# Splitting the build of the second routed row payload between ScalarE and VectorE in the attention/routing pipeline

A Trainium2 kernel in raw Bass, reviewed for correctness before it was run.

## The reference

~~~python
import numpy as np
import jax
import jax.numpy as jnp
def _softmax(x, axis=-1):
    return jax.nn.softmax(x, axis=axis)
def _gelu(x):
    return jax.nn.gelu(x, approximate=True)
def _silu(x):
    return jax.nn.silu(x)
def _sigmoid(x):
    return jax.nn.sigmoid(x)
def _layernorm(x, axis=-1, eps=1e-05):
    m = jnp.mean(x, axis=axis, keepdims=True)
    v = jnp.var(x, axis=axis, keepdims=True)
    return (x - m) / jnp.sqrt(v + eps)
def _scatter_add(tgt, idx, src, axis=0):
    return tgt.at[idx].add(src)
def _segment_sum(src, seg, n):
    return jax.ops.segment_sum(src, seg, n)
kernel_name = 'mk_adj_ffn_d1_adj_r2_bff4db'
def setup_inputs(seed: int=0):
    np.random.seed(seed)
    _w = jnp.asarray
    def _rec_inputs():
        import jax
        import jax.numpy as jnp
        _gk = jax.random.key(seed)
        x = -0.0002928 + 1 * jax.random.normal(jax.random.fold_in(_gk, 1), (64, 128, 128), jnp.float32)
        _w = (1.0 + jnp.arange(128, dtype=jnp.float32)) ** (-0.5)
        _w = _w / _w.mean()
        _pij = jnp.clip(0.03125 * _w[:, None] * _w[None, :], 0.0, 1.0)
        _a = jax.random.uniform(jax.random.fold_in(_gk, 2), (64, 128, 128)) < _pij
        adj = _a.astype(jnp.int32)
        return (x, adj)
    x, adj = _rec_inputs()
    def _L0_gnn_setup():
        import jax, jax.numpy as jnp
        import numpy as np
        ALPHA = 0.2
        NEG_BIG = -9000000000000000.0
        key = jax.random.key(seed)
        k1, k2, k3, k4 = jax.random.split(key, 4)
        B, N, Fin, Fout = (8, 1024, 128, 128)
        h = jax.random.normal(k1, (B, N, Fin), dtype=jnp.float32)
        adj = jax.random.randint(k2, (B, N, N), 0, 2, dtype=jnp.int32)
        gain = 1.414
        limW = gain * np.sqrt(6.0 / (Fin + Fout))
        W = jax.random.uniform(k3, (Fin, Fout), dtype=jnp.float32, minval=-limW, maxval=limW)
        lima = gain * np.sqrt(6.0 / (2 * Fout + 1))
        a = jax.random.uniform(k4, (2 * Fout, 1), dtype=jnp.float32, minval=-lima, maxval=lima)
        return {'h': h, 'adj': adj, 'W': W, 'a': a}
    _L0_gnn_all = _L0_gnn_setup()
    _L0_gnn_in = {k: v for k, v in _L0_gnn_all.items() if k in ('W', 'a')}
    del _L0_gnn_all
    def _L0_ffn_setup():
        import jax, jax.numpy as jnp
        import numpy as np
        D_MODEL = 128
        N_EXPERTS = 16
        HIDDEN = 256
        SCALE = 0.02
        key = jax.random.key(seed)
        ks = jax.random.split(key, 5)
        x = jax.random.normal(ks[0], (4, 4096, D_MODEL), dtype=jnp.float32)
        gate_w = jax.random.normal(ks[1], (D_MODEL, N_EXPERTS), dtype=jnp.float32) * SCALE
        gate_b = jnp.zeros((N_EXPERTS,), dtype=jnp.float32)
        w1 = jax.random.normal(ks[2], (N_EXPERTS, D_MODEL, HIDDEN), dtype=jnp.float32) * SCALE
        w2 = jax.random.normal(ks[3], (N_EXPERTS, D_MODEL, HIDDEN), dtype=jnp.float32) * SCALE
        w3 = jax.random.normal(ks[4], (N_EXPERTS, HIDDEN, D_MODEL), dtype=jnp.float32) * SCALE
        return {'x': x, 'gate_w': gate_w, 'gate_b': gate_b, 'w1': w1, 'w2': w2, 'w3': w3}
    _L0_ffn_all = _L0_ffn_setup()
    _L0_ffn_in = {k: v for k, v in _L0_ffn_all.items() if k in ('gate_w', 'gate_b', 'w1', 'w2', 'w3')}
    del _L0_ffn_all
    return {'x': x, 'adj': adj, 'L0_gnn_W': _L0_gnn_in['W'], 'L0_gnn_a': _L0_gnn_in['a'], 'L0_ffn_gate_w': _L0_ffn_in['gate_w'], 'L0_ffn_gate_b': _L0_ffn_in['gate_b'], 'L0_ffn_w1': _L0_ffn_in['w1'], 'L0_ffn_w2': _L0_ffn_in['w2'], 'L0_ffn_w3': _L0_ffn_in['w3']}
def reference(x, adj, L0_gnn_W, L0_gnn_a, L0_ffn_gate_w, L0_ffn_gate_b, L0_ffn_w1, L0_ffn_w2, L0_ffn_w3):
    import jax
    import jax.numpy as jnp
    def _L0_gnn_ref(h, adj, W, a):
        import jax, jax.numpy as jnp
        import numpy as np
        ALPHA = 0.2
        NEG_BIG = -9000000000000000.0
        Wh = jnp.matmul(h, W)
        Fout = W.shape[1]
        a1 = a[:Fout, 0]
        a2 = a[Fout:, 0]
        s1 = jnp.einsum('bnf,f->bn', Wh, a1)
        s2 = jnp.einsum('bnf,f->bn', Wh, a2)
        e = jax.nn.leaky_relu(s1[:, :, None] + s2[:, None, :], negative_slope=ALPHA)
        masked = jnp.where(adj > 0, e, jnp.full_like(e, NEG_BIG))
        attention = jax.nn.softmax(masked, axis=2)
        h_prime = jnp.matmul(attention, Wh)
        return jax.nn.elu(h_prime)
    def _L0_ffn_ref(x, gate_w, gate_b, w1, w2, w3):
        import jax, jax.numpy as jnp
        import numpy as np
        D_MODEL = 128
        N_EXPERTS = 16
        HIDDEN = 256
        SCALE = 0.02
        n_experts = w1.shape[0]
        logits = jnp.einsum('bsd,de->bse', x, gate_w) + gate_b
        probs = jax.nn.softmax(logits, axis=-1)
        top_probs, top_idx = jax.lax.top_k(probs, 2)
        top_probs = top_probs / jnp.sum(top_probs, axis=-1, keepdims=True)
        dispatch = jnp.sum(jax.nn.one_hot(top_idx, n_experts, dtype=x.dtype) * top_probs[..., None], axis=-2)
        h1 = jnp.einsum('bsd,edh->bseh', x, w1)
        h2 = jnp.einsum('bsd,edh->bseh', x, w2)
        hidden = jax.nn.silu(h1) * h2
        expert_out = jnp.einsum('bseh,eho->bseo', hidden, w3)
        return jnp.einsum('bseo,bse->bso', expert_out, dispatch)
    x = x + _L0_gnn_ref(_layernorm(x, axis=-1), adj, L0_gnn_W, L0_gnn_a)
    x = x + _L0_ffn_ref(_layernorm(x, axis=-1), L0_ffn_gate_w, L0_ffn_gate_b, L0_ffn_w1, L0_ffn_w2, L0_ffn_w3)
    return x
_drawn_inputs = setup_inputs
def setup_inputs(seed=0):
    import zlib
    import numpy as np
    out = dict(_drawn_inputs(seed))
    spreads = {'L0_ffn_gate_b': (0.0, 0.8)}
    factors = {'L0_ffn_gate_w': 8.0, 'L0_ffn_w1': 8.0, 'L0_ffn_w2': 8.0, 'L0_ffn_w3': 8.0}
    for name, (base, spread) in spreads.items():
        noise = np.random.default_rng([zlib.crc32(name.encode()), seed]).standard_normal(out[name].shape)
        drawn = base * np.exp(spread * noise) if base else spread * noise
        out[name] = jnp.asarray(drawn.astype(out[name].dtype))
    for name, factor in factors.items():
        out[name] = (out[name] * factor).astype(out[name].dtype)
    return out
~~~

## The kernel before

This version passed the check below.

Parts that the change does not touch are left out, as marked.

~~~python
from contextlib import ExitStack
import concourse.bass as bass
from concourse import mybir
F32 = mybir.dt.float32
F32R = mybir.dt.float32r
F16 = mybir.dt.float16
BF16 = mybir.dt.bfloat16
I32 = mybir.dt.int32
U32 = mybir.dt.uint32
ALU = mybir.AluOpType
ACT = mybir.ActivationFunctionType
AX_X = mybir.AxisListType.X
P = 128
EPS = 1e-5
ALPHA = 0.2
NEG_BIG = -9000000000000000.0
def gnn_moe_kernel(nc, x, adj, gnn_w, gnn_a, gate_w, gate_b, w1, w2, w3, out):
    B, N, D = x.shape
    E, _, H = w1.shape
    assert N == P and D == P and H == 2 * P and E == 16
    Q = 4
    GROUPS = B // Q
    TOKENS = B * N
    K = 2
    REGION = TOKENS + P
    assert REGION % P == 0
    NOWHERE = K * TOKENS
    ROW = D + 4
    U = 12
    TILES = -(-(K * TOKENS // P + E - 1) // U) * U
    COUNT_BASE = REGION // P
    rows_dram = nc.dram_tensor("dispatched_rows", [E * REGION + P, ROW], F32).ap()
    result_dram = nc.dram_tensor("expert_results", [K * TOKENS, D], F32).ap()
    ctx = ExitStack()
    with ctx:
        def sb(name, shape, dt):
            return ctx.enter_context(nc.sbuf_tensor(name, shape, dt))
        def sem(name):
            return ctx.enter_context(nc.semaphore(name))
        bank = [ctx.enter_context(nc.psum_tensor(f"bank{i}", [P, 512], F32)) for i in range(8)]
# ... lines 41 to 43 left out
        W = 4 * H
# ... lines 45 to 52 left out
        expert_no = sb("expert_no", [P, E], F32)
        dest_all = sb("dest_all", [P, K, B], I32)
        eps_col = sb("eps_col", [P, 1], F32)
        zero_rows = sb("zero_rows", [P, ROW], F32)
# ... lines 57 to 64 left out
        bias_row = sb("bias_row", [1, Q, E], F32)
        adj_s = sb("adj_s", [P, 2, Q * N], I32)
        mask = sb("mask", [P, 2, Q * N], BF16)
        x_stats = sb("x_stats", [P, Q, 6], F32)
# ... lines 69 to 88 left out
        pre = sb("pre", [P, Q * D], F32)
        pay = sb("pay", [P, 2, K, Q, ROW], F32)
        h2T = sb("h2T", [P, Q * N], F32)
        logits = sb("logits", [P, Q, E], F32)
# ... lines 93 to 100 left out
        pos_f = sb("pos_f", [P, K, Q], F32)
        pos = sb("pos", [P, 2, K, Q], I32)
        gate = sb("gate", [P, K, B], F32)
        exp_gap = sb("exp_gap", [P, B], F32)
        gden = sb("gden", [P, B], F32)
        end_f = sb("end_f", [P, E], F32)
        end_i = sb("end_i", [P, E], I32)
        cnt_i = sb("cnt_i", [P, E], I32)
        ntile_i = sb("ntile_i", [P, E], I32)
        ntile_f = sb("ntile_f", [P, E], F32)
        ones_e = sb("ones_e", [P, E], F32)
# ... lines 112 to 117 left out
        tab3 = sb("tab3", [P, 2, U], F32)
        table_e = sb("table_e", [U, P], I32)
        table_r = sb("table_r", [U, P], I32)
        rows = sb("rows", [P, U, ROW], F32)
        xT_hi = sb("xT_hi", [P, 2, P], F32R)
# ... lines 123 to 127 left out
        S = 4
        assert S * K * Q * D == E * 2 * D
        res = w3s[:, :].rearrange("p (s k n) -> p s k n", s=S, k=K)
        X_STARTS = [0, 1, 3]
        X_COUNTS = [1, 2, GROUPS - 3]
# ... lines 133 to 137 left out
        w3_in = sem("w3_in")
        scattered = [[sem(f"scattered{i}_{k}") for k in range(K)] for i in range(2)]
        filled = sem("filled")
        rows_in = [sem(f"rows_in{i}") for i in range(U)]
# ... lines 142 to 170 left out
        x2_done = sem("x2_done")
        pay0_done = sem("pay0_done")
        pay1_done = sem("pay1_done")
        h2T_done = sem("h2T_done")
        h2T_copied = sem("h2T_copied")
# ... lines 176 to 218 left out
        def wait(eng, s, value):
            if not isinstance(value, int) or value > 0:
                eng.wait_ge(s, value)
        def wait_apart(eng, *counts):
            counts = [(s, n if isinstance(n, int) else eng.to_reg(n)) for s, n in counts]
            eng.wait_ge(pool_const, 2)
            for s, n in counts:
                wait(eng, s, n)
        def valid(n, end):
            return not isinstance(n, int) or 0 <= n < end
        def iterations(eng, body):
            for it in range(-2, 4):
# ... lines 231 to 248 left out
        def tile_at(trip, j, ahead):
            trip, j = trip + (j + ahead) // U, (j + ahead) % U
            return trip * U + j, trip, j
        def slot_sent(g, slot):
            return 8 * Q * (g - slot)
        def cols(t, g, n=Q * D):
            return t[:, bass.ds(g * n, n)]
        def fill_up(eng, first, end):
            ends = [eng.alloc_register(f"end{e}") for e in range(first, end)]
            eng.wait_ge(end_done, 1)
            eng.reg_load(ends, end_i[0:1, first:end])
            for reg in ends:
                row = eng.snap(reg, donate=True, min_val=0, max_val=E * REGION - P)
                eng.dma_start(rows_dram[bass.ds(row, P), :], zero_rows[:, :]).then_inc(filled, 16)
        block = ctx.enter_context(nc.Block())
        @block.sync
        def _(sp):
# ... lines 266 to 270 left out
            def load_weights(e, slot):
                wait(sp, w12_lo_done, e - 1)
                for w, column in ((w1, 0), (w2, H)):
                    sp.dma_start(w12[:, slot, column:column + H],
                                 w[bass.ds(e, 1), :, :].rearrange("e d h -> (e d) h")).then_inc(w12_in[slot], 16)
                sp.dma_start(w3s[:, bass.ds(e * (2 * D), 2 * D)].rearrange("p (c d) -> p c d", c=2),
                             w3[bass.ds(e, 1), :, :].rearrange("e (c p) d -> p (e c) d", c=2)).then_inc(w3_in, 16)
            def load_adj(g, slot):
                wait(sp, mask_done, g - 1)
                sp.dma_start(adj_s[:, slot, :].rearrange("p (q m) -> p q m", q=Q),
                             adj_v[:, bass.ds(g * Q, Q), :]).then_inc(adj_in[slot], 16)
            load_x(0)
            sp.dma_start(gw[:, :], gnn_w).then_inc(gnn_in, 16)
# ... lines 284 to 304 left out
            fill_up(sp, 0, E // 2)
            for s in scattered[0] + scattered[1]:
                sp.wait_ge(s, 16 * Q * GROUPS // 2)
            sp.wait_ge(filled, 16 * (E + 1))
            sp.wait_ge(table_done, 1)
            def load_rows(trip, j):
                first = sp.value_load(table_r[j:j + 1, bass.ds(trip, 1)], min_val=0, max_val=E * REGION)
                wait(sp, y_out[j], trip * 16)
                sp.dma_start(rows[:, j, :], rows_dram[bass.ds(first, P), :]).then_inc(rows_in[j], 16)
            for j in range(U):
                load_rows(0, j)
# ... lines 316 to 321 left out
            def load_res(g, s):
                wait(sp, sum_done, g - S + 1)
                for k in range(K):
                    sp.dma_start(res[:, s, k, :].rearrange("p (q d) -> p q d", q=Q),
                                 res_v[:, k, bass.ds(g * Q, Q), :]).then_inc(res_in[s], 16)
            for s in range(S):
                load_res(s, s)
# ... lines 329 to 333 left out
        def _(pool):
# ... lines 335 to 344 left out
            nc.gpsimd.iota(tile_no[:, :], [[1, U]], base=0, channel_multiplier=U,
                           allow_small_or_imprecise_dtypes=True)
            nc.gpsimd.iota(dest_all[:, :, :], [[TOKENS, K], [N, B]], base=0, channel_multiplier=1)
            nc.gpsimd.iota(count[:, :], [[COUNT_BASE, E]], base=0, channel_multiplier=0,
                           allow_small_or_imprecise_dtypes=True).then_inc(pool_const, 1)
            def scatter(g, slot):
                wait_apart(pool, (pos_done, g + 1),
                           (pay1_done, g + 1))
                for k in range(K):
                    for q in range(Q):
                        nc.gpsimd.indirect_dma_start(
                            out=rows_dram, out_offset=bass.IndirectOffsetOnAxis(
                                ap=pos[:, slot, k, q:q + 1].bitcast(U32), axis=0),
                            in_=pay[:, slot, k, q, :], in_offset=None,
                        ).then_inc(scattered[slot][k], 16)
            with pool.Fori(0, GROUPS // 2) as pair:
                scatter(pair * 2, 0)
                scatter(pair * 2 + 1, 1)
            def send_y(trip, j):
                wait_apart(pool, (y_copied, trip * U + (j + 1)))
                nc.gpsimd.indirect_dma_start(
                    out=result_dram, out_offset=bass.IndirectOffsetOnAxis(
                        ap=rows[:, j, D:D + 1].bitcast(U32), axis=0),
                    in_=y[:, j, :], in_offset=None, bounds_check=NOWHERE - 1, oob_is_err=False,
# ... lines 369 to 378 left out
        def _(pe):
# ... lines 380 to 388 left out
            def body(it, s):
# ... lines 390 to 406 left out
                if valid(g, GROUPS):
                    pe.wait_ge(pay0_done, g + 1)
                    wait(pe, h2T_copied, g)
                    for q in range(Q):
                        last = nc.tensor.transpose(h2T_ps[:, q * N:(q + 1) * N], pay[:, 1 - s, 0, q, 0:D], ident[:, :])
                    last.then_inc(h2T_done, 1)
                g = it
# ... lines 414 to 434 left out
                if valid(g, GROUPS):
                    if isinstance(g, int) and g == 0:
                        pe.wait_ge(gate_in, 16 * (1 + Q))
                    pe.wait_ge(h2T_copied, g + 1)
# ... lines 439 to 478 left out
            def load_expert(trip, j):
                pe.reg_load(expert_reg[j], table_e[j:j + 1, bass.ds(trip, 1)])
            def read_expert(j):
                expert[j] = pe.snap(expert_reg[j], min_val=0, max_val=E - 1)
            load_expert(0, 0)
            def tile(trip, j):
# ... lines 485 to 489 left out
                if valid(n, TILES):
                    if j < 3:
                        read_expert(m)
                    w = w3s[:, bass.ds(expert[m] * (2 * D), 2 * D)]
                    pe.wait_ge(hidT_copied, n + 1)
                    wait(pe, y_copied, n - 1)
                    for c in range(2):
                        last = nc.tensor.matmul(y_ps[m % 2][:, 0:D], hidT[:, m % 2, c * P:(c + 1) * P],
                                                w[:, c * D:(c + 1) * D], start=(c == 0), stop=(c == 1))
                    last.then_inc(y_done, 1)
                n, tr, m = tile_at(trip, j, -1)
                if valid(n, TILES):
                    pe.wait_ge(hid_done, n + 1)
                    for c in range(2):
                        last = nc.tensor.transpose(gT_ps[m % 2][:, c * P:(c + 1) * P],
                                                   hid[:, m % 2, c * P:(c + 1) * P], ident[:, :])
                    last.then_inc(hidT_done, 1)
                n, tr, m = tile_at(trip, j, 1)
                if valid(n, TILES):
                    read_expert(m)
                    w = w12_split[:, bass.ds(expert[m] * W, W)]
                    pe.wait_ge(xT_lo_done, n + 1)
                    for k, (rows_part, w_part) in enumerate(((xT_hi, 0), (xT_lo, 0), (xT_hi, 2 * H))):
                        last = nc.tensor.matmul(mlp_ps[m % 2][:, :], rows_part[:, m % 2, :], w[:, w_part:w_part + 2 * H],
                                                start=(k == 0), stop=(k == 2))
                    last.then_inc(mlp_done, 1)
                n, tr, m = tile_at(trip, j, 2)
                if valid(n, TILES) and not (isinstance(n, int) and n == 0):
                    load_expert(tr, m)
            tiles(pe, tile)
        @block.scalar
        def _(act):
            nc.scalar.preload_act_table_set("natural_log_exp_and_others")
            act.wait_ge(gwT_done, 1)
            nc.scalar.activation(gwT[:, :], hT_ps[:, 0:P], ACT.Copy).then_inc(gwT_copied, 1)
            act.wait_ge(wa_done, 1)
            nc.scalar.activation(wa_rep[:, :, :], z_ps[:, 0:2 * P], ACT.Copy).then_inc(wa_copied, 1)
            def body(it, s):
                g = it
                if valid(g, GROUPS):
                    act.wait_ge(hT_done, g + 1)
                    wait(act, wh_done, g)
                    nc.scalar.activation(hT[:, :], hT_ps[:, :], ACT.Copy).then_inc(hT_copied, 1)
                g = it - 1
                if valid(g, GROUPS):
                    act.wait_ge(e_done, g + 1)
                    wait(act, pT_done, g)
                    for q in range(Q):
                        last = nc.scalar.activation(prob[:, q * N:(q + 1) * N], neg_e[:, q * N:(q + 1) * N], ACT.Exp,
                                                    bias=neg_max[:, 1 - s, q:q + 1], scale=-1.0,
                                                    accum_out=row_sum[:, 1 - s, q:q + 1])
                    last.then_inc(prob_done, 1)
                g = it - 2
                if valid(g, GROUPS):
                    act.wait_ge(v_done, g + 1)
                    wait(act, x2_done, g)
                    nc.scalar.activation(exp_v[:, :], v1m[:, :], ACT.Exp, bias=ones_e[:, 0:1]).then_inc(exp_done, 1)
                g = it - 3
                if valid(g, GROUPS):
                    act.wait_ge(h2T_done, g + 1)
                    wait(act, logit_done, g)
                    nc.scalar.activation(h2T[:, :], h2T_ps[:, :], ACT.Copy).then_inc(h2T_copied, 1)
                g = it + 1
                if valid(g, GROUPS):
                    wait_apart(act, (rstd_done, g + 1),
                               (hT_done, g))
                    for q in range(Q):
                        last = nc.scalar.activation(h[:, q * D:(q + 1) * D], x_all[:, bass.ds(g * (Q * D) + q * D, D)],
                                                    ACT.Identity, bias=shift[:, Q + q:Q + q + 1],
                                                    scale=rstd[:, Q + q:Q + q + 1])
                    last.then_inc(h_done, 1)
                g = it - 1
                if valid(g, GROUPS):
                    act.wait_ge(pT_done, g + 1)
                    wait(act, o_done, g)
                    nc.scalar.activation(probT[:, :], pT_ps[:, :], ACT.Copy).then_inc(pT_copied, 1)
                g = it
                if valid(g, GROUPS):
                    act.wait_ge(z_done, g + 1)
                    wait(act, e_done, g)
                    nc.scalar.activation(relu_z[:, :], z_ps[:, :], ACT.Relu, scale=1 / ALPHA - 1).then_inc(relu_done, 1)
                if valid(it + 2, GROUPS) or valid(it - 2, GROUPS):
                    act.wait_ge(stats_done, it + 3)
                    nc.scalar.activation(lnv[:, :], mv[:, :, 1], ACT.Ln, bias=eps_col[:, 0:1]).then_inc(ln_done, 1)
                    act.wait_ge(ln_done, it + 3)
                    nc.scalar.activation(rs0[:, :], lnv[:, :], ACT.Exp, scale=-0.5).then_inc(rs_done, 1)
                e = it - 1
                if valid(e, E):
                    wait_apart(act, (w12_in[1 - s], (e - (1 - s)) * 16 + 32))
                    nc.scalar.activation(w12_split[:, bass.ds(e * W, 2 * H)], w12[:, 1 - s, :], ACT.Copy).then_inc(w12_hi_done, 1)
                g = it
                if valid(g, GROUPS):
                    act.wait_ge(wh_done, g + 1)
                    wait(act, o_done, g - 1)
                    nc.scalar.activation(wh[:, s, :], wh_ps[:, :], ACT.Copy, bias=-1.0).then_inc(wh_copied, 1)
                g = it - 2
                if valid(g, GROUPS):
                    counts = [(rstd_done, g + 5)]
                    if not isinstance(g, int) or g >= 2:
                        counts += [(scattered[s][0], slot_sent(g, s))]
                    wait_apart(act, *counts)
                    for q in range(Q):
                        last = nc.scalar.activation(pay[:, s, 0, q, 0:D], x_all[:, bass.ds(g * (Q * D) + q * D, D)],
                                                    ACT.Identity, bias=shift[:, q:q + 1], scale=rstd[:, q:q + 1])
                    last.then_inc(pay0_done, 1)
            iterations(act, body)
            act.wait_ge(gap_done, GROUPS)
            nc.scalar.activation(exp_gap[:, :], gap[:, :], ACT.Exp).then_inc(gap_exp, 1)
            fill_up(act, E // 2, E)
            nc.scalar.preload_act_table_set("silu_and_others")
            def tile(trip, j):
                n, tr, m = tile_at(trip, j, 0)
                if valid(n, TILES):
                    act.wait_ge(mlp_done, n + 1)
                    wait(act, hid_done, n - 1)
                    nc.scalar.activation(silu[:, m % 2, :], mlp_ps[m % 2][:, 0:H], ACT.Silu).then_inc(silu_done, 1)
                n, tr, m = tile_at(trip, j, 2)
                if valid(n, TILES):
                    act.wait_ge(xT_done, n + 1)
                    wait(act, mlp_done, n - 1)
                    nc.scalar.activation(xT_hi[:, m % 2, :], xT_ps[m % 2][:, 0:P], ACT.Copy).then_inc(xT_hi_done, 1)
                n, tr, m = tile_at(trip, j, -2)
                if valid(n, TILES):
                    act.wait_ge(y_done, n + 1)
                    wait(act, y_out[m], tr * 16)
                    nc.scalar.activation(y[:, m, :], y_ps[m % 2][:, 0:D], ACT.Copy).then_inc(y_copied, 1)
            tiles(act, tile)
            out_v = out.rearrange("b n f -> n b f")
            with act.Fori(0, GROUPS) as g:
                act.wait_ge(sum_done, g + 1)
                act.dma_start(out_v[:, bass.ds(g * Q, Q), :],
                              cols(x_all, g).rearrange("p (q f) -> p q f", q=Q)).then_inc(out_done, 16)
        @block.vector
        def _(dve):
            nc.vector.memset(eps_col[:, :], EPS)
            nc.vector.memset(ones_row[:, :], 1.0)
            nc.vector.memset(ones_e[:, :], 1.0)
            nc.vector.memset(mv[:, :, :], 1.0)
            nc.vector.memset(pay[:, :, :, :, D + 1:ROW], 0.0)
            nc.vector.memset(zero_rows[:, 0:D], 0.0)
            nc.vector.memset(zero_rows[:, D:ROW].bitcast(I32), NOWHERE).then_inc(dve_const, 1)
            dve.wait_ge(pool_const, 2)
            nc.vector.tensor_copy(ident_b[:, :], ident[:, :])
            nc.vector.tensor_scalar(region_no[:, :], expert_no[:, :], float(REGION), None, ALU.mult)
            dve.wait_ge(gnn_in, 32)
            for k in range(2):
                last = nc.vector.tensor_copy(a_rep[:, k, :], a_col[:, k:k + 1].to_broadcast([P, P]))
            last.then_inc(a_spread, 1)
            def body(it, s):
                newton = valid(it + 2, GROUPS) or valid(it - 2, GROUPS)
                n = it + 2
                if valid(n, GROUPS):
                    for part, start in enumerate(X_STARTS):
                        if isinstance(n, int) and n == start:
                            dve.wait_ge(x_in[part], 16 * X_COUNTS[part])
                    wait_apart(dve, (stats_done, n))
                    for q in range(Q):
                        last = nc.vector.bn_stats(x_stats[:, q, :], x_all[:, bass.ds(n * (Q * D) + q * D, D)])
                    last.then_inc(x_stats_done, 1)
                g = it - 2
                if valid(g, GROUPS):
                    xg = cols(x_all, g)
                    dve.wait_ge(prob_done, g + 1)
                    nc.vector.reciprocal(inv_sum[:, :], row_sum[:, s, :]).then_inc(inv_done, 1)
                    dve.wait_ge(o_done, g + 1)
                    dve.wait_ge(inv_done, g + 1)
                    wait(dve, exp_done, g)
                    nc.vector.tensor_tensor(v1m[:, :].rearrange("p (q d) -> p q d", q=Q),
                                            o_ps[:, :].rearrange("p (q d) -> p q d", q=Q),
                                            inv_sum[:, :].unsqueeze(2).to_broadcast([P, Q, D]),
                                            ALU.mult).then_inc(v_done, 1)
                m = it + 1
                if valid(m, GROUPS):
                    dve.wait_ge(adj_in[1 - s], (m - (1 - s)) * 8 + 16)
                    wait(dve, z_done, m - 1)
                    nc.vector.tensor_scalar(mask[:, 1 - s, :], adj_s[:, 1 - s, :], 0, NEG_BIG, ALU.is_le, ALU.mult)\
                        .then_inc(mask_done, 1)
                if valid(g, GROUPS):
                    dve.wait_ge(v_done, g + 1)
                    nc.vector.scalar_tensor_tensor(pre[:, :], v1m[:, :], -1.0, xg, ALU.max, ALU.add).then_inc(pre_done, 1)
                g = it - 3
                if valid(g, GROUPS):
                    counts = [(pay0_done, g + 1)]
                    if not isinstance(g, int) or g >= 2:
                        counts += [(scattered[1 - s][1], slot_sent(g, 1 - s))]
                    wait_apart(dve, *counts)
                    nc.vector.tensor_copy(pay[:, 1 - s, 1, :, 0:D], pay[:, 1 - s, 0, :, 0:D])
                    nc.vector.tensor_copy(pay[:, 1 - s, :, :, D].bitcast(I32), dest_all[:, :, bass.ds(g * Q, Q)])\
                        .then_inc(pay1_done, 1)
                g = it - 2
                if valid(g, GROUPS):
                    dve.wait_ge(exp_done, g + 1)
                    dve.wait_ge(pre_done, g + 1)
                    nc.vector.scalar_tensor_tensor(xg, exp_v[:, :], 1.0, pre[:, :], ALU.min, ALU.add)\
                        .then_inc(x2_done, 1)
                if valid(g, GROUPS):
                    wait_apart(dve, (x2_done, g + 1))
                    for q in range(Q):
                        last = nc.vector.bn_stats(x2_stats[:, q, :], x_all[:, bass.ds(g * (Q * D) + q * D, D)])
                    last.then_inc(x2_stats_done, 1)
                if valid(n, GROUPS):
                    wait_apart(dve, (x_stats_done, n + 1),
                               (rstd_done, n))
                    for q in range(Q):
                        last = nc.vector.bn_aggr(mv[:, Q + q, :], x_stats[:, q, :])
                    if not valid(g, GROUPS):
                        last.then_inc(stats_done, 1)
                if valid(g, GROUPS):
                    wait_apart(dve, (x2_stats_done, g + 1),
                               (rstd_done, it + 2))
                    for q in range(Q):
                        last = nc.vector.bn_aggr(mv[:, q, :], x2_stats[:, q, :])
                    last.then_inc(stats_done, 1)
                g = it - 3
                if valid(g, GROUPS):
                    dve.wait_ge(logit_done, g + 1)
                    nc.vector.tensor_copy(logits[:, :, :], logit_ps[:, 0:Q * E]).then_inc(logit_copied, 1)
                    wait_apart(dve, (logit_copied, g + 1))
                    for q in range(Q):
                        last = nc.vector.max(top[:, q, :], logits[:, q, :])
                    last.then_inc(top_done, 1)
                    wait_apart(dve, (top_done, g + 1))
                    for q in range(Q):
                        last = nc.vector.max_index(top_i[:, q, :], top[:, q, :], logits[:, q, :])
                    last.then_inc(top_i_done, 1)
                if newton:
                    dve.wait_ge(rs_done, it + 3)
                    nc.vector.scalar_tensor_tensor(rs1[:, :], mv[:, :, 1], EPS, rs0[:, :], ALU.add, ALU.mult)\
                        .then_inc(rs1_done, 1)
                if valid(g, GROUPS):
                    dve.wait_ge(top_i_done, g + 1)
                    nc.vector.tensor_tensor(
                        chosen[:, :, :, :],
                        expert_no[:, :].unsqueeze(1).unsqueeze(1).to_broadcast([P, K, Q, E]),
                        top_i[:, :, 0:K].rearrange("p q k -> p k q").unsqueeze(3).to_broadcast([P, K, Q, E]),
                        ALU.is_equal).then_inc(each_chosen, 1)
                if newton:
                    dve.wait_ge(rs1_done, it + 3)
                    nc.vector.scalar_tensor_tensor(rs2[:, :], rs1[:, :], -0.5, rs0[:, :], ALU.mult, ALU.mult)\
                        .then_inc(rs2_done, 1)
                if valid(g, GROUPS):
                    nc.vector.tensor_tensor(gap[:, bass.ds(g * Q, Q)], top[:, :, 1], top[:, :, 0], ALU.subtract)\
                        .then_inc(gap_done, 1)
                if newton:
                    dve.wait_ge(rs2_done, it + 3)
                    wait(dve, pay0_done, it - 2)
                    if valid(it + 1, GROUPS):
                        wait(dve, h_done, it + 2)
                    nc.vector.scalar_tensor_tensor(rstd[:, :], rs2[:, :], 1.5, rs0[:, :], ALU.add, ALU.mult)\
                        .then_inc(r_done, 1)
                if valid(g, GROUPS):
                    dve.wait_ge(each_chosen, g + 1)
                    wait(dve, rank_done, g)
                    nc.vector.tensor_tensor(chosen_h[:, :, :], chosen[:, 0, :, :], chosen[:, 1, :, :], ALU.add)\
                        .then_inc(chosen_done, 1)
                if newton:
                    dve.wait_ge(r_done, it + 3)
                    nc.vector.scalar_tensor_tensor(shift[:, :], mv[:, :, 0], -1.0, rstd[:, :], ALU.mult, ALU.mult)\
                        .then_inc(rstd_done, 1)
                if valid(g, GROUPS):
                    dve.wait_ge(chosen_done, g + 1)
                    nc.vector.tensor_reduce(group_n[:, :], chosen_h[:, :, :].rearrange("p q e -> p e q"),
                                            AX_X, ALU.add).then_inc(group_n_done, 1)
                g = it
                if valid(g, GROUPS):
                    wait_apart(dve, (relu_done, g + 1),
                               (prob_done, g))
                    for q in range(Q):
                        last = nc.vector.tensor_tensor_reduce(
                            neg_e[:, q * N:(q + 1) * N], z_ps[:, q * N:(q + 1) * N], relu_z[:, q * N:(q + 1) * N],
                            -ALPHA, 3.0e38, ALU.add, ALU.min, neg_max[:, s, q:q + 1])
                    last.then_inc(e_done, 1)
                e = it - 1
                if valid(e, E):
                    wait_apart(dve, (w12_hi_done, e + 1))
                    nc.vector.tensor_tensor(w12_split[:, bass.ds(e * W + 2 * H, 2 * H)], w12[:, 1 - s, :],
                                            w12_split[:, bass.ds(e * W, 2 * H)].bitcast(F32),
                                            ALU.subtract).then_inc(w12_lo_done, 1)
                g = it - 3
                if valid(g, GROUPS):
                    dve.wait_ge(rank_done, g + 1)
                    nc.vector.tensor_tensor(
                        rank_of[:, :, :, :],
                        rank_ps[:, 0:Q * E].rearrange("p (q e) -> p q e", q=Q).unsqueeze(1).to_broadcast([P, K, Q, E]),
                        chosen[:, :, :, :], ALU.mult).then_inc(rank_of_done, 1)
                    dve.wait_ge(group_n_done, g + 1)
                    nc.vector.tensor_tensor(count[:, :], count[:, :], group_n[:, :], ALU.add).then_inc(count_done, 1)
                    dve.wait_ge(rank_of_done, g + 1)
                    nc.vector.tensor_reduce(pos_f[:, :, :], rank_of[:, :, :, :], AX_X, ALU.add).then_inc(pos_f_done, 1)
                    dve.wait_ge(pos_f_done, g + 1)
                    nc.vector.tensor_copy(pos[:, 1 - s, :, :], pos_f[:, :, :]).then_inc(pos_done, 1)
            iterations(dve, body)
            dve.wait_ge(total_done, 1)
            nc.vector.tensor_copy(end_i[:, :], rank_ps[:, 0:E]).then_inc(end_done, 1)
            nc.vector.scalar_tensor_tensor(cnt_i[:, :], rank_ps[:, 0:E], float(P - 1), region_no[:, :],
                                           ALU.add, ALU.subtract).then_inc(tab_step, 1)
            dve.wait_ge(tab_step, 1)
            nc.vector.tensor_scalar(ntile_i[:, :], cnt_i[:, :], 7, None, ALU.arith_shift_right).then_inc(tab_step, 1)
            dve.wait_ge(tab_step, 2)
            nc.vector.tensor_copy(ntile_f[:, :], ntile_i[:, :]).then_inc(tab_step, 1)
            dve.wait_ge(tab_step, 3)
            nc.vector.tensor_tensor_scan(last_tile[:, :], ones_e[:, :], ntile_f[:, :], 0.0, ALU.mult, ALU.add)
            nc.vector.tensor_scalar(skip[:, :], ntile_f[:, :], -float(P), float(REGION), ALU.mult, ALU.add)\
                .then_inc(tab_step, 1)
            dve.wait_ge(tab_step, 4)
            nc.vector.tensor_tensor(passed[:, :, :], tile_no[:, :].unsqueeze(2).to_broadcast([P, U, E]),
                                    last_tile[:, :].unsqueeze(1).to_broadcast([P, U, E]), ALU.is_ge)\
                .then_inc(tab_step, 1)
            dve.wait_ge(tab_step, 5)
            nc.vector.tensor_tensor(passed_skip[:, :, :], passed[:, :, :],
                                    skip[:, :].unsqueeze(1).to_broadcast([P, U, E]), ALU.mult)
            nc.vector.tensor_reduce(tab[:, 0, :], passed[:, :, :], AX_X, ALU.add).then_inc(tab_step, 1)
            dve.wait_ge(tab_step, 6)
            nc.vector.tensor_reduce(tab[:, 1, :], passed_skip[:, :, :], AX_X, ALU.add)
            nc.vector.tensor_scalar(tab3[:, 0, :], tab[:, 0, :], float(E - 1), None, ALU.min).then_inc(tab_step, 1)
            dve.wait_ge(tab_step, 7)
            nc.vector.scalar_tensor_tensor(tab2[:, 1, :], tile_no[:, :], float(P), tab[:, 1, :], ALU.mult, ALU.add)\
                .then_inc(tab_step, 1)
            dve.wait_ge(tab_step, 8)
            nc.vector.tensor_scalar(tab3[:, 1, :], tab2[:, 1, :], float(E * REGION), None, ALU.min).then_inc(tab_done, 1)
            dve.wait_ge(tabT_done, 1)
            nc.vector.tensor_copy(table_e[:, :], logit_ps[0:U, 0:P])
            nc.vector.tensor_copy(table_r[:, :], logit_ps[0:U, P:2 * P]).then_inc(table_done, 1)
            dve.wait_ge(gap_exp, 1)
            nc.vector.tensor_scalar(gden[:, :], exp_gap[:, :], 1.0, None, ALU.add).then_inc(gate_step, 1)
            dve.wait_ge(gate_step, 1)
            nc.vector.reciprocal(gate[:, 0, :], gden[:, :]).then_inc(gate_step, 1)
            dve.wait_ge(gate_step, 2)
            nc.vector.tensor_tensor(gate[:, 1, :], exp_gap[:, :], gate[:, 0, :], ALU.mult).then_inc(gate_step, 1)
            def tile(trip, j):
                n, tr, m = tile_at(trip, j, 0)
                if valid(n, TILES):
                    dve.wait_ge(silu_done, n + 1)
                    wait(dve, hidT_done, n - 1)
                    nc.vector.tensor_tensor(hid[:, m % 2, :], silu[:, m % 2, :], mlp_ps[m % 2][:, H:2 * H], ALU.mult)\
                        .then_inc(hid_done, 1)
                n, tr, m = tile_at(trip, j, -1)
                if valid(n, TILES):
                    dve.wait_ge(hidT_done, n + 1)
                    wait(dve, y_done, n - 1)
                    nc.vector.tensor_copy(hidT[:, m % 2, :], gT_ps[m % 2][:, 0:H]).then_inc(hidT_copied, 1)
                n, tr, m = tile_at(trip, j, 2)
                if valid(n, TILES):
                    dve.wait_ge(xT_hi_done, n + 1)
                    nc.vector.tensor_tensor(xT_lo[:, m % 2, :], xT_ps[m % 2][:, 0:P], xT_hi[:, m % 2, :].bitcast(F32),
# ... lines 835 to 837 left out
            def gate_results(trip, s):
                g = trip * S + s
                dve.wait_ge(res_in[s], trip * 32 + 32)
                r = res[:, s, :, :].rearrange("p k (q d) -> p k q d", q=Q)
                nc.vector.tensor_tensor(r, r, gate[:, :, bass.ds(g * Q, Q)].unsqueeze(3).to_broadcast([P, K, Q, D]),
                                        ALU.mult).then_inc(gated_done, 1)
            def add_results(g, s):
# ... lines 845 to 855 left out
_INS = ["x", "adj", "L0_gnn_W", "L0_gnn_a", "L0_ffn_gate_w", "L0_ffn_gate_b", "L0_ffn_w1", "L0_ffn_w2", "L0_ffn_w3"]
def kernel(**inputs):
# ... lines 858 to 862 left out
    for name in _INS:
        a = np.ascontiguousarray(inputs[name])
        arrays[f"in_{name}"] = a
        args.append(nc.dram_tensor(f"in_{name}", a.shape, mybir.dt.from_np(a.dtype), kind="ExternalInput").ap())
    x = arrays["in_x"]
    args.append(nc.dram_tensor("out", x.shape, mybir.dt.from_np(x.dtype), kind="ExternalOutput").ap())
# ... lines 869 to 872 left out
~~~

## The change

The change takes load off VectorE in the pipelined attention and routing loop. The copy of the normalised rows from the k=0 payload to the k=1 payload moves to ScalarE, which already wrote the k=0 half, and ScalarE now raises `pay1_done`. The small copy of destination numbers into column D stays on VectorE, next to the write of `pos`, so that `pos_done` covers both. The Pool scatter still waits for `pos_done` and `pay1_done` before it sends a group.

~~~diff
--- before.py
+++ after.py
@@ -548,8 +548,15 @@
                 if valid(g, GROUPS):
                     act.wait_ge(h2T_done, g + 1)
                     wait(act, logit_done, g)
                     nc.scalar.activation(h2T[:, :], h2T_ps[:, :], ACT.Copy).then_inc(h2T_copied, 1)
+                g = it - 3
+                if valid(g, GROUPS):
+                    counts = [(pay0_done, g + 1)]
+                    if not isinstance(g, int) or g >= 2:
+                        counts += [(scattered[1 - s][1], slot_sent(g, 1 - s))]
+                    wait_apart(act, *counts)
+                    nc.scalar.activation(pay[:, 1 - s, 1, :, 0:D], pay[:, 1 - s, 0, :, 0:D], ACT.Copy).then_inc(pay1_done, 1)
                 g = it + 1
                 if valid(g, GROUPS):
                     wait_apart(act, (rstd_done, g + 1),
                                (hT_done, g))
@@ -666,17 +673,8 @@
                         .then_inc(mask_done, 1)
                 if valid(g, GROUPS):
                     dve.wait_ge(v_done, g + 1)
                     nc.vector.scalar_tensor_tensor(pre[:, :], v1m[:, :], -1.0, xg, ALU.max, ALU.add).then_inc(pre_done, 1)
-                g = it - 3
-                if valid(g, GROUPS):
-                    counts = [(pay0_done, g + 1)]
-                    if not isinstance(g, int) or g >= 2:
-                        counts += [(scattered[1 - s][1], slot_sent(g, 1 - s))]
-                    wait_apart(dve, *counts)
-                    nc.vector.tensor_copy(pay[:, 1 - s, 1, :, 0:D], pay[:, 1 - s, 0, :, 0:D])
-                    nc.vector.tensor_copy(pay[:, 1 - s, :, :, D].bitcast(I32), dest_all[:, :, bass.ds(g * Q, Q)])\
-                        .then_inc(pay1_done, 1)
                 g = it - 2
                 if valid(g, GROUPS):
                     dve.wait_ge(exp_done, g + 1)
                     dve.wait_ge(pre_done, g + 1)
@@ -776,8 +774,9 @@
                     nc.vector.tensor_tensor(count[:, :], count[:, :], group_n[:, :], ALU.add).then_inc(count_done, 1)
                     dve.wait_ge(rank_of_done, g + 1)
                     nc.vector.tensor_reduce(pos_f[:, :, :], rank_of[:, :, :, :], AX_X, ALU.add).then_inc(pos_f_done, 1)
                     dve.wait_ge(pos_f_done, g + 1)
+                    nc.vector.tensor_copy(pay[:, 1 - s, :, :, D].bitcast(I32), dest_all[:, :, bass.ds(g * Q, Q)])
                     nc.vector.tensor_copy(pos[:, 1 - s, :, :], pos_f[:, :, :]).then_inc(pos_done, 1)
             iterations(dve, body)
             dve.wait_ge(total_done, 1)
             nc.vector.tensor_copy(end_i[:, :], rank_ps[:, 0:E]).then_inc(end_done, 1)
~~~

## The check

The check is the build for the chip, then a run in the instruction-level simulator with its race detector on. The run must end, and the outputs must be finite and agree with the reference within bounds. The ways it can end:

A. it passes
B. a data race: two accesses to the same memory (SBUF, PSUM or DRAM) that nothing orders, a PSUM bank conflict among them
C. a semaphore race: a wait that different increments can meet, or an increment or clear that is not ordered with a wait and can change what the wait sees
D. deadlock or hang: instructions wait on each other for ever, whether the build finds the cycle, the simulator stops, or the run times out
E. NaN or inf turns up in an output or on the way
F. wrong values: finite, but they differ from the reference by more than the check allows
G. a read of memory that was never written or still holds another tile's data, or an access out of bounds
H. the build refuses the kernel: no space, an operand or instruction that the hardware rules do not allow, or a check of the builder such as low-precision accumulation
I. the chip stops the program with an error

## The review, before the run

**Payload rows, k=1.** ScalarE writes `pay[:, 1 - s, 1, :, 0:D]` after `(pay0_done, g + 1)` and, from g=2, `scattered[1 - s][1]`. The count `8 * Q * (g - slot)` fits: g=15, slot 1 gives 448, which is seven earlier groups of 4×16. Safe.

**Scatter's inputs.** Pool waits for `pos_done` and `pay1_done`. The column-D copy precedes the `pos` copy on VectorE's in-order queue, so `pos_done` covers it. The old code relied on the same pattern. `pay1_done` still has one incrementing engine and one increment per group.

**Deadlock.** At trip `it`, ScalarE's new wait needs the scatter of group it-5. That needs VectorE and ScalarE work of trip it-2. ScalarE's existing pay0 wait already needs group it-4. No cycle.

**Shapes and numerics.** An fp32 `ACT.Copy` between SBUF views of [P, Q, D] is legal and exact enough. Copy already runs under this table set. ScalarE's 0:D and VectorE's column D are disjoint bytes.

**`shift` and `rstd` reuse.** VectorE keeps its explicit `wait(dve, pay0_done, it - 2)`, so losing the other `pay0_done` wait does no harm here.

**Column D and `pos` reuse: the doubtful place.** VectorE rewrites `pay[:, 1 - s, :, :, D]` and `pos[:, 1 - s, :, :]` for group g. The k=0 and k=1 scatters of group g-2 read those same bytes, as payload rows and as offsets. Formerly VectorE waited for `scattered[1 - s][1]` itself. That wait now sits on ScalarE only, so VectorE needs a chain through ScalarE.

- k=0: ScalarE's pay0 write waits for `scattered[s][0]`. PE waits for `pay0_done`, and VectorE waits for `logit_done`. Ordered on every trip.
- k=1, trips up to 15: VectorE waits for `relu_done` at `it + 1` before the last section. ScalarE issues that relu after its new wait. Ordered.
- k=1, trips 16 and 17: relu is off, but `newton` holds because it-2 is 14 or 15. VectorE waits for `rs_done`, which ScalarE raises after the new wait. Ordered.
- k=1, trip 18: g=15, s=0, slot 1. Relu needs it<16 and `newton` needs it-2<16, so both are off. ScalarE's body holds only the h2T copy and then the new block.

On trip 18 the only ScalarE event VectorE sees, through PE and `logit_done`, is `h2T_copied`. It is raised before the wait for `scattered[1][1]` ≥ 448. VectorE's other waits there are on its own steps, on PE's rank and, inside `wait_apart`, on `pool_const`, which carries nothing about the scatters. `pay1_done` goes only to Pool.

The k=1 scatters of group 13 read `pay[:, 1, 1, q, :]` and `pos[:, 1, 1, q]`. VectorE's trip-18 writes to both are therefore unordered with them.

The k=0 completions of group 13 do not help. Those DMAs were issued before the k=1 ones, and the Trainium skill's page "DMA: Bandwidth & Descriptors" says that only a DMA's full completion count shows it is done. Even queue order would need a later DMA, such as one of group 14, and nothing VectorE waits for on trip 18 observes one.

In time, the group-13 scatter has probably drained about two trips earlier, so values would likely be right. A detector that follows semaphore order should still report it. The left-out PE lines could hide another edge, but no shown line outside ScalarE's new block and SP's final waits takes `scattered[..][1]`.

**Least trust:** the new VectorE line `nc.vector.tensor_copy(pay[:, 1 - s, :, :, D].bitcast(I32), ...)` and the `pos` copy after it, on the final drain trip.

Chances: A 14%, B 79%, C 2%, D 2%, E 0%, F 1%, G 1%, H 1%, I 0%.

Forecast: B

## The result

The version failed with a data race.

~~~text
RaceCondition: Single-core race (core 0)
WRITE(pay) without proper synchronization with prior op READ(pay) that updates scattered1_1 to 400, but this WRITE only waited on scattered1_1 >= 384. The prior op is SDMA packets on SWDGE queue 0 (qPoolDynamic) engines 0,1,2,3,4,5,6,7,8,9,10,11,12,13,14,15 (#108 on engine 0).
Prior Instruction I-784 :  PL DMACopy out=[dt.float32@dispatched_rows_set:[[132, 133248], [1, 132]]] in=[dt.float32@pay_set+1584:[[2112, 128], [1, 132]], dt.uint32@pos_set+12:[[16, 128], [1, 1]], R[Pool_last_index_782]] queue=qPoolDynamic mode=Copy oob_is_err=True cce_op=AluOpType.bypass single_packet=False ant_dge_precooked=False  update:S[scattered1_1]+=16
Current Instruction I-4885 : DVE TensorCopy wait:S[pos_f_done]>=16 out=[dt.int32@pay_set+1184:[[2112, 128], [132, 8]]] in=[dt.int32@dest_all_set+60:[[128, 128], [64, 2], [1, 4]]] 
~~~

## The repair

A later version passed the same check. Against the failing version:

~~~diff
--- before.py
+++ after.py
@@ -769,18 +769,19 @@
                     nc.vector.tensor_tensor(
                         rank_of[:, :, :, :],
                         rank_ps[:, 0:Q * E].rearrange("p (q e) -> p q e", q=Q).unsqueeze(1).to_broadcast([P, K, Q, E]),
                         chosen[:, :, :, :], ALU.mult).then_inc(rank_of_done, 1)
                     dve.wait_ge(group_n_done, g + 1)
                     nc.vector.tensor_tensor(count[:, :], count[:, :], group_n[:, :], ALU.add).then_inc(count_done, 1)
                     dve.wait_ge(rank_of_done, g + 1)
                     nc.vector.tensor_reduce(pos_f[:, :, :], rank_of[:, :, :, :], AX_X, ALU.add).then_inc(pos_f_done, 1)
                     dve.wait_ge(pos_f_done, g + 1)
+                    wait_apart(dve, (pay1_done, g + 1))
                     nc.vector.tensor_copy(pay[:, 1 - s, :, :, D].bitcast(I32), dest_all[:, :, bass.ds(g * Q, Q)])
                     nc.vector.tensor_copy(pos[:, 1 - s, :, :], pos_f[:, :, :]).then_inc(pos_done, 1)
             iterations(dve, body)
             dve.wait_ge(total_done, 1)
             nc.vector.tensor_copy(end_i[:, :], rank_ps[:, 0:E]).then_inc(end_done, 1)
             nc.vector.scalar_tensor_tensor(cnt_i[:, :], rank_ps[:, 0:E], float(P - 1), region_no[:, :],
                                            ALU.add, ALU.subtract).then_inc(tab_step, 1)
             dve.wait_ge(tab_step, 1)
             nc.vector.tensor_scalar(ntile_i[:, :], cnt_i[:, :], 7, None, ALU.arith_shift_right).then_inc(tab_step, 1)
~~~

## Why

The fault is a write to reused buffers without a wait for their last readers. The change moved `wait_apart(dve, *counts)`, which holds `(scattered[1 - s][1], slot_sent(g, 1 - s))`, from VectorE to ScalarE. Two VectorE writes that depended on it stayed behind: the copy into `pay[:, 1 - s, :, :, D]` and the copy into `pos[:, 1 - s, :, :]`.

The message fixes the trip.

- The write reads `dest_all_set+60`. The index is `g * Q` with Q = 4, so g = 15. `S[pos_f_done]>=16` is `g + 1` and agrees. As g is `it - 3`, this is trip 18, the last.
- The write begins at `pay_set+1184`, which is 1056 + 128: slot 1, k=0, q=0, column D. It has eight elements 132 apart, so it covers both k and all four q.
- The read begins at `pay_set+1584`, which is 1056 + 528: slot 1, k=1, q=0. Its offset operand `pos_set+12` is the same slot, k and q.
- The read brings `scattered1_1` to 400. A slot-1 group adds 4 × 16 = 64, so groups 1, 3, 5, 7, 9 and 11 give 384. The first k=1 scatter of group 13 gives 400.

The full requirement for group 15 is `slot_sent(15, 1)` = 8 × 4 × 14 = 448. ScalarE waits for that on trip 18, but VectorE does not learn of it.

VectorE knew only 384, which is `slot_sent(13, 1)`. ScalarE waited for it on trip 16, in the block for group 13. It raised `rs_done` later in that trip, and VectorE waits for `rs_done`.

On earlier trips such a later ScalarE event always follows the new wait. Up to trip 15 it is `relu_done`, and on trips 16 and 17 it is `rs_done`. On trip 18 the relu, `lnv` and `rs0` blocks are all invalid. The h2T copy precedes the new wait, so `h2T_copied`, and `logit_done` after it, carry nothing about `scattered[1][1]` reaching 448.

The k=0 scatters are ordered. ScalarE waits for `scattered[s][0]` before it writes the k=0 payload of group 15. `pay0_done`, PE and `logit_done` pass that on to VectorE.

The repair adds one line, `wait_apart(dve, (pay1_done, g + 1))`, before the two copies. On trip 18 it asks for `pay1_done` of 16. ScalarE raises that after its copy, which follows its wait for 448. Both VectorE writes then follow all k=1 scatters of group 13. This cures the fault, because it puts a real completion wait ahead of the overwrite. The later version passed the check, and no other line differs from the failing version.

A direct VectorE wait for `scattered[1 - s][1]` should order the writes as well; not run.

The message reports a race on `pay` alone. Whether the unordered write to `pos` would have been reported next is not shown, though the same added wait covers it. ScalarE's copy and its own waits have no part in the fault.

## On a chip

The missing order is real, but whether it would do harm on a chip depends on timing, and no chip run is shown. By the code, a late k=1 scatter of group 13 could take group 15's offsets from `pos` or its destination number from column D, and so send a row or its result to the wrong place. The Trainium skill's page "DMA: Bandwidth & Descriptors" says that only a DMA's full completion count shows it is done, and VectorE had no wait for that count.

## The review in hindsight

The review named the fault, the write, the trip and the missing count of 448. The deciding step was to ask, for each range of trips, which ScalarE event VectorE sees after the wait that had moved. That showed relu and `newton` both off on trip 18. Its group-13 reader matches the message, and its 448 for the last slot-1 group agrees with the message's 384 and 400 at 64 per slot-1 group.

One statement went further than the code: "the group-13 scatter has probably drained about two trips earlier". What happens two trips earlier is only its release, since `pos_done` of 14 is raised at the end of VectorE's trip 16. Pool then has eight indirect DMAs to issue per group, and VectorE's only later evidence is that the k=0 half has completed. How soon the k=1 half drains is not shown.

## What to carry to other kernels

When a wait moves to another engine together with one instruction, list every other access that stood behind it on the old engine, and find the semaphore that still carries the order to each. Check that chain on the first and last trips of a software pipeline separately, because a chain that runs through a neighbouring stage disappears when that stage is not valid. If the instruction that moved already raises a completion semaphore after the wait, a wait for that semaphore on the old engine is one candidate for restoring the order; check that the count it asks for can be reached only after the moved wait of that trip, and that the new wait closes no cycle.
